# A change to a kernel

A Trainium2 kernel in raw Bass. Each change is traced through the code before it is run; then its result is given, and at the end why.

## The inputs

The reference program's inputs, by name, type and shape:

~~~text
L0_attn_x: float32 [2, 1024, 256]
L0_attn_W_K: float32 [16, 128, 256]
L0_attn_W_Q: float32 [16, 128, 256]
L0_attn_W_V: float32 [16, 128, 256]
L0_attn_W_O: float32 [256, 2048]
L0_ffn_router_weight: float32 [32, 256]
L0_ffn_e_score_correction_bias: float32 [32]
L0_ffn_gate_proj: float32 [32, 128, 256]
L0_ffn_up_proj: float32 [32, 128, 256]
L0_ffn_down_proj: float32 [32, 256, 128]
L0_ffn_shared_gate: float32 [256, 256]
L0_ffn_shared_up: float32 [256, 256]
L0_ffn_shared_down: float32 [256, 256]
~~~

## The kernel

This version passes the check below. Parts that the changes do not touch are left out, as marked.

~~~python
import concourse.bass as bass
import numpy as np
from concourse import mybir
from contextlib import ExitStack
F32 = mybir.dt.float32
F32R = mybir.dt.float32r
BF16 = mybir.dt.bfloat16
ALU = mybir.AluOpType
ACT = mybir.ActivationFunctionType
AX = mybir.AxisListType
P = 128
B, S, D = 2, 1024, 256
H, DH = 16, 128
E, I, SI = 32, 128, 256
G, TOPG, TOPK = 8, 4, 8
# ... lines 16 to 19 left out
ND = D // P
NT = S // P
NQ = 512
NC = S // NQ
BC = NQ // P
PAIRS = H // 2
EX = E + SI // I
# ... lines 27 to 36 left out
MIDDLE = """
# ... lines 38 to 56 left out
def items(order):
    return [(w[0], *(int(i) for i in w[1:].split(".")), *([0] * ("." not in w))) for w in order.split()]
PROJ = [(1, "q", 0), (1, "k", 0), (1, "q", 1), (1, "k", 1),
        (0, "q", 0), (0, "k", 0), (0, "q", 1), (0, "k", 1)] + [(None, "v", n) for n in range(NT // 2)]
NX = len(PROJ)
X_OWN = 4
ROWS = 2 * NT
TRS = 2 * (BC + NT)
BANKED = TRS + 2 * 2 * NC
NP = B * PAIRS
STATS, APPLY = 2 * BC + 1, BC + 4
TILES = 96
PT = TILES // 2
# ... lines 70 to 78 stand in the diff
TASKS = [("s", 0, NT), ("m", 0, PT), ("m", 1, PT), ("s", 1, NT)]
TAIL = 36
COMBINE = NT + PT + 6
YQ, XQ, GATHERS = 4, 4, 64
SCATTER_FROM, GATHER_FROM = 15, 15 + NT * TOPK // 2
def task(g):
    for what, b, n in TASKS:
        if g < n:
            return what, b, g
# ... lines 88 to 93 left out
def after_attention():
# ... lines 95 to 99 left out
    for n in range(TAIL):
        step = step_items(n)
        for at in (1, 3) if n < 12 else (2,):
            if extra:
                step.insert(at, extra.pop(0))
# ... lines 105 to 122 left out
START, PAIR, MIDDLE = items(START), items(PAIR), items(MIDDLE)
# ... lines 124 to 129 left out
def walk(order):
    count = {"TW": 0, "V": 0, "XYLMQJZ": 0}
    for kind, k, n in order:
# ... lines 133 to 141 left out
    return sum(kind in "XYLMQJZ" for kind, _, _ in order)
# ... lines 143 to 153 left out
def each_pair(engine, pair, unroll_from=NP, loop_to=NP):
    for first, end, order, x_before in RUNS:
        b = first // PAIRS
        if end - first == 1 or first >= unroll_from:
            for p in range(first, end):
                pair(b, p, order, (p - first) * NX + x_before)
        else:
            with engine.Fori(first, min(end, loop_to) if first < loop_to else end) as p:
                pair(b, p, order, (p - first) * NX + x_before)
            for p in range(loop_to, end) if first < loop_to else ():
                pair(b, p, order, (p - first) * NX + x_before)
def pow_count(q):
    return sum(5 if n in NEWTON else 1 for n in range(q))
def apply_count(q):
    return sum(BC if n in NEWTON else APPLY for n in range(q))
# ... lines 169 to 176 left out
def layer(nc, x, w_a, w_b, w_o, router, bias, experts, out):
    with ExitStack() as ctx:
        build(nc, ctx, x, w_a, w_b, w_o, router, bias, experts, out)
def build(nc, ctx, x, w_a, w_b, w_o, router, bias, experts, out):
    def sb(name, shape, dt=F32, until=ctx):
# ... lines 182 to 188 stand in the diff
    xT_lo = sb("xT_lo", [P, ND, B * S], F32R)
    ident, ident_bf = sb("ident", [P, P]), sb("ident_bf", [P, P], BF16)
    causal = sb("causal", [P, P], BF16)
    zero, neg_half = sb("zero", [P, 1]), sb("neg_half", [P, 1])
    xn = sb("xn", [P, NT, D])
# ... lines 194 to 196 left out
    raw_a, a_hi, a_lo = sb("raw_a", [P, 1024]), sb("a_hi", [P, 1024], F32R), sb("a_lo", [P, 1024], F32R)
# ... lines 198 to 200 left out
    rw, bias_bc = sb("router_w", [P, ND, E]), sb("bias_bc", [P, E])
    rw_hi, rw_lo = sb("router_hi", [P, ND, E], F32R), sb("router_lo", [P, ND, E], F32R)
# ... lines 203 to 222 left out
    expT_b1, counts_b1 = raw_a[0:E, :], raw_b[:, 0:(NT + 1) * E]
    with ExitStack() as attention:
        prob = [sb(f"prob{c}", [P, BC, NQ * (c + 1)], F32, attention) for c in range(NC)]
        pT_hi = [sb(f"pT_hi{n}", [P, NQ], F32R, attention) for n in range(3)]
        pT_lo = [sb(f"pT_lo{n}", [P, NQ], F32R, attention) for n in range(3)]
        split_to = [sb(f"split_to{n}", [P, 2 * GU + 2 * D], F32R, attention) for n in range(2)]
        raw = [sb(f"raw{n}", [P, GU + D], F32, attention) for n in range(2)]
# ... lines 230 to 237 left out
        raw_o = sb("raw_o", [P, 2, D], F32, attention)
        o_hi = [sb(f"o_hi{a}", [P, D], F32R, attention) for a in range(2)]
        o_lo = [sb(f"o_lo{a}", [P, D], F32R, attention) for a in range(2)]
        pL_hi, pL_lo = [sb(w, [P, 2 * P], F32R, attention) for w in ("pL_hi", "pL_lo")]
        z_hi, z_lo = [sb(w, [P, NQ], F32R, attention) for w in ("z_hi", "z_lo")]
    with ExitStack() as routing:
        sb("below_split", [P, 6 * S + 6 * NQ], F32, routing)
        room_b0 = [sb(f"room{n}", [P, S], F32, routing) for n in range(3)]
# ... lines 246 to 264 stand in the diff
    rooms = [[r[:, :] for r in room_b0], [r[:, :] for r in room_b1]]
    rank_parts = [[rooms[b][1][:, n * NQ:(n + 1) * NQ].rearrange("p (t g h) -> p t g h", g=G, h=G)
                   for n in range(2)] for b in range(B)]
    expT, counts = [expT_b0[:, :], expT_b1], [counts_b0[:, :], counts_b1]
# ... lines 269 to 273 left out
    ps_s = [ctx.enter_context(nc.psum_tensor(f"ps_s{n}", [P, S], F32)) for n in range(2)]
    ps_t = [ctx.enter_context(nc.psum_tensor(f"ps_t{n}", [P, NQ], F32)) for n in range(2)]
    ps_z = ctx.enter_context(nc.psum_tensor("ps_z", [P, NQ], F32))
    ps_x = ctx.enter_context(nc.psum_tensor("ps_x", [P, NQ], F32))
    ps_gu = [ps_s[n][:, 0:NQ] for n in range(2)]
    ps_xT = [ps_s[n][:, NQ:] for n in range(2)]
    ps_hT = ps_t[0][:, 0:D]
    ps_y = [ps_t[1][:, :], ps_z[:, :]]
    s_const, s_load = sem("const"), [sem(f"load{n}") for n in range(B * NT // 2)]
    s_in, s_router = sem("in"), sem("router")
    s_raw_a, s_raw_b = sem("raw_a"), sem("raw_b")
    s_raw_o = [sem(f"raw_o{a}") for a in range(2)]
    s_stats, s_pow, s_apply = sem("stats"), sem("pow"), sem("apply")
    s_a, s_b, s_v1 = sem("split_a"), sem("split_b"), sem("split_v1")
    s_o = [sem(f"split_o{a}") for a in range(2)]
    s_pool = sem("pool_hi")
    s_scores, s_max, s_exp = sem("scores"), sem("max"), sem("exp")
    s_bank, s_hi, s_bank_free = sem("bank"), sem("pT_hi"), sem("bank_free")
    s_pv = sem("pv")
    s_x, s_x_hi, s_x_free = sem("x"), sem("x_hi"), sem("x_free")
    s_z_hi, s_z_lo = sem("z_hi"), sem("z_lo")
    s_inv = sem("inv_sum")
    s_route, s_seen, s_slots, s_tables = sem("route"), sem("seen"), sem("slots"), sem("tables")
# ... lines 297 to 304 stand in the diff
    s_ys = [sem(f"ys{n}") for n in range(YQ)]
    s_yg, s_acc = [sem(f"yg{n}") for n in range(GATHERS)], sem("acc")
    s_need = sem("need")
    s_out = [sem(f"out{b}") for b in range(B)]
    EXP0, BANK0, PV0, X0, O0 = 2, 2, 3, 1, 1
    WS0, YS0 = 16, 16
# ... lines 311 to 317 left out
    X_TOKENS = X0 + X_LAST + count_of(LAST, ("Y", 2 * NC - 1, ND - 1)) + 1
    def y_done(b, t):
        return 2 * NT + b * TILES + t
    block = ctx.enter_context(nc.Block())
    @block.sync
    def _(sp):
        for n in range(B * NT // 2):
            b, t = divmod(2 * n, NT)
            sp.dma_start(acc[:, 2 * n:2 * n + 2, :],
                         x[b, t * P:(t + 2) * P, :].rearrange("(t p) d -> p t d", p=P))\
                .then_inc(s_load[n], 16)
# ... lines 329 to 412 stand in the diff
            sp.wait_ge(s_acc, b * NT * TOPK + done)
            sp.dma_start(out[b, t * P:(t + 2) * P, :].rearrange("(t p) d -> p t d", p=P),
                         acc[:, 2 * n:2 * n + 2, :]).then_inc(s_out[b], 16)
        for b in range(B):
            sp.wait_ge(s_out[b], 16 * NT // 2)
        for n in range(YQ):
            sp.wait_ge(s_ys[n], YS0 + 16 * B * PT // 2 // YQ)
    @block.gpsimd
    def _(pool):
# ... lines 422 to 427 left out
        for m in (ident, ident_bf):
            pool.affine_select(out=m[:, :], in_=m[:, :], compare_op=ALU.not_equal, fill=1.0,
                               base=0, pattern=[[-1, P]], channel_multiplier=1).then_inc(s_const, 1)
        pool.affine_select(out=causal[:, :], in_=causal[:, :], compare_op=ALU.is_ge, fill=MASKED,
# ... lines 432 to 435 left out
        def split(hi, lo, src, count, done):
            pool.tensor_tensor(hi, src, zero[:, 0:1].to_broadcast([P, src.shape[-1]]),
                               ALU.add).then_inc(s_pool, 1)
            pool.wait_ge(s_pool, count + 1)
            pool.tensor_tensor(lo, src, hi.bitcast(F32), ALU.subtract).then_inc(done, 1)
        def power(q):
            pool.wait_ge(s_stats, (q + 1) * STATS)
            k, own = q % 2, pow_count(q)
# ... lines 444 to 448 left out
            pool.wait_ge(s_pow, own + 1)
            pool.tensor_tensor(tmp[:, k, :], inv[:, k, :], inv[:, k, :], ALU.mult).then_inc(s_pow, 1)
            pool.wait_ge(s_pow, own + 2)
            pool.tensor_tensor(tmp2[:, k, :], tmp[:, k, :], var[:, k, :], ALU.mult).then_inc(s_pow, 1)
            pool.wait_ge(s_pow, own + 3)
            pool.tensor_scalar(tmp[:, k, :], tmp2[:, k, :], -0.5, 1.5, ALU.mult, ALU.add).then_inc(s_pow, 1)
            pool.wait_ge(s_pow, own + 4)
            pool.tensor_tensor(scale[:, k, :], inv[:, k, :], tmp[:, k, :], ALU.mult).then_inc(s_pow, 1)
        def split_a(count):
            for part in range(2):
                at = slice(part * 512, (part + 1) * 512)
# ... lines 460 to 489 left out
        pool.affine_select(out=tri[:, :], in_=tri[:, :], compare_op=ALU.is_gt, fill=0.0,
                           base=0, pattern=[[1, P]], channel_multiplier=-1).then_inc(s_const, 1)
        pool.affine_select(out=below[:, :, :], in_=below[:, :, :], compare_op=ALU.is_gt, fill=0.0,
                           base=0, pattern=[[1, E], [-1, E]], channel_multiplier=0).then_inc(s_const, 1)
        pool.affine_select(out=earlier[:, :, :], in_=earlier[:, :, :], compare_op=ALU.is_gt, fill=0.0,
                           base=0, pattern=[[1, G], [-1, G]], channel_multiplier=0).then_inc(s_const, 1)
        def split_v1(p, count, x_before):
            pool.wait_ge(s_x_free, x_before + X0)
            pool.wait_ge(s_pv, PV0 + p * TRS)
            split(flat(v_hi[1]), flat(v_lo[1]), flat(v_raw), count, s_v1)
        def split_o1(p, count):
# ... lines 501 to 510 stand in the diff
                xs[b], bass.IndirectOffsetOnAxis(ap=slots[b][:, t, k:k + 1], axis=0),
                xn[:, t, :], None).then_inc(s_xs[b], 16)
        def paced_scatters(p, values, done):
            for n, v in enumerate(values):
                pool.wait_ge(s_pv, PV0 + p * TRS + v)
                scatter(0, (p - PAIRS - 3) * 16 + done + n)
# ... lines 517 to 524 stand in the diff
                split_a(n)
                n += 2
                if order is MIDDLE:
                    power(2)
                    power(3)
                elif order is ROUTE:
# ... lines 531 to 543 stand in the diff
            dispatching = not early and p >= PAIRS + 3
            if dispatching:
                if p == PAIRS + 3:
                    pool.wait_ge(s_slots, 1)
                    pool.wait_ge(s_zeroed, 16 * B * PAIRS)
# ... lines 549 to 551 left out
            split(b_hi[:, :], b_lo[:, :], raw_b[:, :], n, s_b)
            if dispatching:
                paced_scatters(p, range(5, 13), 3)
            pool.wait_ge(s_raw_o[0], 16 * p + 32)
            pool.wait_ge(s_pv, PV0 + p * TRS + t_count(2, 0) + 1)
            split(o_hi[0][:, :], o_lo[0][:, :], raw_o[:, 0, :], n + 1, s_o[0])
# ... lines 558 to 566 stand in the diff
        def behind_task(g):
            pool.wait_ge(s_y, 2 * g + 2)
        def gather(b, i):
            t, k = gathered(i)
            n = (b * NT * TOPK + i) % GATHERS
            pool.indirect_dma_start(
                yg[n], None, xs[b],
                bass.IndirectOffsetOnAxis(ap=slots[b][:, t, k:k + 1], axis=0)).then_inc(s_yg[n], 16)
# ... lines 575 to 594 left out
    def _(pe):
        pe.sem_inc(s_pv, PV0)
        pe.wait_ge(s_const, 8)
        def three(to, w_hi, w_lo, m_hi, m_lo, start, stop, joins=False):
            pe.matmul(to, w_hi, m_hi, start=start, stop=False, skip_group_check=joins)
            pe.matmul(to, w_hi, m_lo, start=False, stop=False, skip_group_check=joins)
            return pe.matmul(to, w_lo, m_hi, start=False, stop=stop, skip_group_check=joins)
        def transpose_xn(q, d, bank):
            for t in range(BC):
                pe.wait_ge(s_apply, apply_count(q + 1) - BC + t + 1)
                last = pe.transpose(bank[:, t * P:(t + 1) * P],
                                    xn[:, q % NC * BC + t, d * P:(d + 1) * P], ident[:, :])
            last.then_inc(s_x, 1)
        def project(b, n, bank, weights):
            a, what, part = PROJ[n]
            if a == 1:
                pe.wait_ge(s_b, weights)
                w_hi, w_lo = b_hi, b_lo
            else:
                pe.wait_ge(s_a, weights)
                w_hi, w_lo = a_hi, a_lo
            if what == "v":
                for j in range(2):
                    t = b * S + (2 * part + j) * P
                    for d in range(ND):
                        m = slice(512 + d * 2 * DH, 512 + (d + 1) * 2 * DH)
                        last = three(bank[:, j * 2 * DH:(j + 1) * 2 * DH],
                                     xT_hi[:, d, t:t + P], xT_lo[:, d, t:t + P],
                                     w_hi[:, m], w_lo[:, m], d == 0, d == ND - 1)
            else:
                at = 0 if what == "q" else ND * DH
                t = b * S + part * NQ
                for d in range(ND):
                    w = slice(at + d * DH, at + (d + 1) * DH)
                    last = three(bank[:, :], w_hi[:, w], w_lo[:, w], xT_hi[:, d, t:t + NQ],
                                 xT_lo[:, d, t:t + NQ], d == 0, d == ND - 1)
            last.then_inc(s_x, 1)
        def scores(a, r, row, x_need):
# ... lines 633 to 635 left out
            to = ps_s[r % 2]
            pe.matmul(to[:, r * P:(r + 1) * P], ident_bf[:, :], causal[:, :], start=True, stop=False,
                      skip_group_check=True)
            for k0 in range(0, width(r), NQ):
                k1 = max(min(width(r), k0 + NQ), k0 + 2 * P)
                diagonal = k0 <= r * P < k1
                last = three(to[:, k0:k1], q_hi[a][:, q], q_lo[a][:, q], k_hi[a][:, k0:k1],
                             k_lo[a][:, k0:k1], not diagonal, True, diagonal)
            last.then_inc(s_scores, 1)
        def transpose(c, n, bank, use, rows):
            pe.wait_ge(s_bank_free, use + BANK0 - 1)
            pe.wait_ge(s_exp, rows + EXP0)
            for j in range(max(n - c * BC, 0), BC):
                last = pe.transpose(bank[:, j * P:(j + 1) * P], prob[c][:, j, n * P:(n + 1) * P],
                                    ident[:, :])
            last.then_inc(s_bank, 1)
        def times_v(a, c, n, t, t_use):
# ... lines 653 to 659 left out
            three(ps_z[:, q0:], v_hi[a][:, n, :], v_lo[a][:, n, :], m_hi, m_lo, n == 0,
                  n == (c + 1) * BC - 1).then_inc(s_pv, 1)
        def project_out(a, n, bank, use, chunk, weights):
            pe.wait_ge(s_bank_free, use + BANK0 - 1)
            pe.wait_ge(s_z_lo, chunk)
            pe.wait_ge(s_o[a], weights)
            for j in range(2):
                q = slice((2 * n + j) * P, (2 * n + j + 1) * P)
                last = three(bank[:, j * D:(j + 1) * D], z_hi[:, q], z_lo[:, q],
                             o_hi[a][:, :], o_lo[a][:, :], True, True)
            last.then_inc(s_bank, 1)
# ... lines 671 to 687 left out
        def logits(b, c, to):
            at = slice(b * S + c * NQ, b * S + (c + 1) * NQ)
            for d in range(ND):
                last = three(to[0:E, :], rw_hi[:, d, :], rw_lo[:, d, :], xT_hi[:, d, at],
                             xT_lo[:, d, at], d == 0, d == ND - 1)
            last.then_inc(s_x, 1)
        def transpose_scores(to, b):
            for t in range(NT):
                last = pe.transpose(to[:, t * E:(t + 1) * E], expT[b][:, t * P:(t + 1) * P],
                                    ident[0:E, 0:E])
            last.then_inc(s_x, 1)
        def count_ranks(b):
            pe.wait_ge(s_seen, b + 1)
            pe.matmul(ps_x[:, 0:NT * E], ones[:, :], seen[:, 0:NT, :].rearrange("p t e -> p (t e)"),
                      start=True, stop=False)
            pe.matmul(ps_x[:, 0:NT * E], tri[:, :], flat(chosen), start=False, stop=True)
            pe.matmul(ps_x[:, NT * E:(NT + 1) * E], ones[:, :], seen[:, NT, :],
# ... lines 705 to 711 stand in the diff
                word = pe.value_load(owners[b][0:1, w:w + 1], min_val=0, max_val=2 ** (WORD + 4) - 1)
                at_tile["word"], at_tile["expert"] = word, pe.snap(word & (E - 1))
            else:
                at_tile["expert"] = pe.snap(at_tile["expert"] + (at_tile["growth"] & 1), min_val=0,
                                            max_val=E - 1)
            at_tile["growth"] = at_tile["word"] >> (5 + n)
            return at_tile["expert"]
        def gate_up(g):
            what, b, i = task(g)
# ... lines 721 to 751 stand in the diff
            u = g - NT
            if u % 2 == 0:
                pe.wait_ge(s_xq[u // 2 % XQ], 16 * (u // 2 // XQ) + 16)
            for j in range(2):
                for d in range(ND):
                    at = (j * ND + d) * P
                    last = pe.transpose(ps_xT[u % 2][:, at:at + P],
                                        xq[u // 2 % XQ][:, u % 2 * 2 + j, d * P:(d + 1) * P], ident[:, :])
            last.then_inc(s_xT, 1)
        def transpose_h(g):
            if g == 0:
                pe.wait_ge(s_bank_free, BANK0 + NP * BANKED)
# ... lines 764 to 766 left out
            for j in range(2):
                last = pe.transpose(ps_hT[:, j * I:(j + 1) * I], h[g % 2][:, j * I:(j + 1) * I], ident[:, :])
            last.then_inc(s_hT, 1)
        def down(g):
            what, _, _ = task(g)
            if g == NTASK - 1:
                pe.wait_ge(s_hT_out, g + 1)
            if g == 0:
                pe.wait_ge(s_bank_free, BANK0 + NP * BANKED)
            elif g == 1:
                pe.wait_ge(s_z_lo, NP * 4)
# ... lines 778 to 781 left out
            for j in range(2):
                at = slice(j * I, (j + 1) * I)
                to = ps_y[g % 2][:, 0:D] if what == "s" else ps_y[g % 2][:, j * D:(j + 1) * D]
                last = pe.matmul(to, hT[g % 2][:, at], downs[g][j],
                                 start=what == "m" or j == 0, stop=what == "m" or j == 1)
                if what == "m":
# ... lines 788 to 794 stand in the diff
            elif kind == "B":
                transpose_h(g)
            elif kind == "C":
                down(g)
            elif kind == "E":
                transpose_rows(g)
        for kind, k, n, m in walk(START):
# ... lines 802 to 806 left out
            elif kind == "X":
                half = 1 if PROJ[k][1] != "v" and PROJ[k][2] == 1 or k >= X_OWN + 6 else 0
                pe.wait_ge(s_x_free, X0 + count_of(START, ("Y", half, ND - 1)) + 1)
# ... lines 810 to 814 left out
        def pair(b, p, order, x_before):
            then = 1 if order is MIDDLE else b
            for kind, k, n, m in walk(order):
                if kind in "XYLMQJZ":
                    pe.wait_ge(s_x_free, x_before + m + X0)
                if kind == "X":
                    own = k < X_OWN
                    project(b if own else then, k, ps_x,
                            p + 1 if own else 2 * (p + 1) + (1 if k < X_OWN + 4 else 2))
                elif kind == "Y":
                    transpose_xn(norm_of(order, k), n, ps_x)
                elif kind == "L":
                    logits(k, n, ps_x)
                elif kind == "M":
                    transpose_scores(ps_x, k)
                elif kind == "Q":
                    count_ranks(k)
                elif kind == "J":
                    pe.wait_ge(s_slots, k + 1)
                    turn(ps_x[0:NT * TOPK, 0:P], best[:, :, :].rearrange("p t k -> p (t k)"), P)
                elif kind == "Z":
                    turn(ps_x[0:1, 0:NT * TOPK], worst[k], NT * TOPK)
                elif kind in "ABCE":
                    moe(kind, k)
                else:
                    attend(kind, k, n, m, p, order, x_before)
        each_pair(pe, pair)
        for kind, g, _ in tail_items():
            moe(kind, g)
    @block.scalar
    def _(act):
        act.dma_start(raw_a[:, :], w_a[0]).then_inc(s_raw_a, 16)
# ... lines 847 to 849 left out
        def xn_high(half, d, bank, use):
            act.wait_ge(s_x, use + 1)
            act.activation(xT_hi[:, d, half * NQ:(half + 1) * NQ], bank[:, :],
                           ACT.Copy).then_inc(s_x_hi, 1)
        def project(n, bank, use):
            a, what, part = PROJ[n]
            act.wait_ge(s_x, use + 1)
            if what == "v":
# ... lines 858 to 860 left out
                act.activation(v_hi[0][:, t, :], src[:, 0], ACT.Copy).then_inc(s_x_hi, 1)
# ... lines 862 to 864 left out
            else:
                act.activation(k_hi[a][:, part * NQ:(part + 1) * NQ], bank[:, :],
                               ACT.Copy).then_inc(s_x_hi, 1)
# ... lines 868 to 873 left out
        def attend(kind, k, n, m, p):
# ... lines 875 to 879 left out
            elif kind == "T":
                t = t_count(k, n)
                act.wait_ge(s_bank, p * BANKED + m + 1)
                act.wait_ge(s_pv, p * TRS + t + PV0 - 2)
                j = max(n - c * BC, 0)
                to = pL_hi[:, P:] if j == BC - 1 else pT_hi[t % 3][:, j * P:]
                act.activation(to, ps_t[m % 2][:, j * P:], ACT.Copy).then_inc(s_hi, 1)
            elif kind == "V" and n == (c + 1) * BC - 1:
                act.wait_ge(s_pv, p * TRS + m + PV0 + 1)
                act.activation(z_hi[:, :], ps_z[:, :], ACT.Copy).then_inc(s_z_hi, 1)
        def load_rows(q):
# ... lines 891 to 893 left out
            act.dma_start(xq[q % XQ], xs[b][i * NQ:(i + 1) * NQ, :].rearrange("(t p) d -> p t d", p=P))\
                .then_inc(s_xq[q % XQ], 16)
        def rows_due(u):
            q = u // 2 + XQ
            if u % 2 == 0 or q >= B * PT // 2 or PT // 2 <= q < PT // 2 + XQ - 2:
                return []
            return range(PT // 2, q + 1) if q == PT // 2 + XQ - 2 else [q]
        def store_rows(q):
            b, i = divmod(q, PT // 2)
            act.wait_ge(s_y_out, 2 * q + 2)
            act.dma_start(xs[b][i * NQ:(i + 1) * NQ, :].rearrange("(t p) d -> p t d", p=P),
                          yq[q % YQ].rearrange("p (t d) -> p t d", d=D)).then_inc(s_ys[q % YQ], 16)
        def moe(kind, g):
            what, b, i = task(g)
            u = g - NT
            if kind == "A":
                act.wait_ge(s_gu, g + 1)
# ... lines 911 to 913 left out
                if g == 0:
                    for q in range(XQ):
                        load_rows(q)
            elif kind == "B":
                act.wait_ge(s_hT, g + 1)
                if g >= 2:
                    act.wait_ge(s_y, 2 * g - 2)
                act.activation(hT[g % 2], ps_hT, ACT.Copy).then_inc(s_hT_out, 1)
                if 3 <= u <= B * PT + 1 and u % 2:
                    store_rows(u // 2 - 1)
            elif kind == "C" and what == "m":
                act.wait_ge(s_y, 2 * g + 2)
                q = u // 2
                if q >= YQ and u % 2 == 0:
                    act.wait_ge(s_ys[q % YQ], YS0 + 16 * (q // YQ))
# ... lines 929 to 937 stand in the diff
            bank = [ps_x, ps_z][(m or 0) % 2]
            if kind == "Y":
                xn_high(k, n, bank, m)
# ... lines 941 to 944 left out
        def pair(_, p, order, x_before):
            for kind, k, n, m in walk(order):
                if kind == "X":
                    project(k, ps_x, x_before + m)
                elif kind == "Y":
                    xn_high(k, n, ps_x, x_before + m)
                elif kind == "L":
                    act.wait_ge(s_x, x_before + m + 1)
                    act.activation(expT[k][:, n * NQ:(n + 1) * NQ], ps_x[0:E, :], ACT.Exp,
                                   scale=-1.0).then_inc(s_x_hi, 1)
                elif kind == "M":
                    act.wait_ge(s_x, x_before + m + 1)
                    act.activation(flat(score), ps_x[:, 0:NT * E], ACT.Copy).then_inc(s_x_hi, 1)
                elif kind == "Q":
                    act.wait_ge(s_x, x_before + m + 1)
                    act.activation(counts[k], ps_x[:, 0:(NT + 1) * E], ACT.Copy).then_inc(s_x_hi, 1)
                elif kind == "J":
                    act.wait_ge(s_x, x_before + m + 1)
                    act.activation(worst_by[k], ps_x[0:NT * TOPK, 0:P], ACT.Copy).then_inc(s_x_hi, 1)
                elif kind == "Z":
                    act.wait_ge(s_x, x_before + m + 1)
                    act.activation(worst_row[k], ps_x[0:1, 0:NT * TOPK], ACT.Copy).then_inc(s_x_hi, 1)
                elif kind in "ABCE":
                    moe(kind, k)
                elif kind in "RTVW":
                    attend(kind, k, n, m, p)
        each_pair(act, pair)
        for kind, g, _ in tail_items():
# ... lines 973 to 975 left out
    def _(dve):
        dve.sem_inc(s_bank_free, BANK0)
        dve.sem_inc(s_x_free, X0)
        def norm(q, stage):
# ... lines 980 to 982 left out
            if stage < 2:
                own = q * STATS
                for t in range(2 * stage, 2 * stage + 2):
                    dve.bn_stats(stats[:, k, t, :], acc[:, tile + t, :]).then_inc(s_stats, 1)
                if stage == 1:
                    dve.wait_ge(s_stats, own + BC)
                    for t in range(BC):
                        dve.bn_aggr(mv[:, k, t, :], stats[:, k, t, :]).then_inc(s_stats, 1)
                    dve.wait_ge(s_stats, own + 2 * BC)
# ... lines 992 to 994 left out
            if stage == 2:
                own = apply_count(q)
                dve.wait_ge(s_pow, pow_count(q + 1))
                if q not in NEWTON:
                    dve.tensor_tensor(tmp[:, k, :], inv[:, k, :], inv[:, k, :],
                                      ALU.mult).then_inc(s_apply, 1)
                    dve.wait_ge(s_apply, own + 1)
                    dve.tensor_tensor(tmp2[:, k, :], tmp[:, k, :], var[:, k, :],
                                      ALU.mult).then_inc(s_apply, 1)
                    dve.wait_ge(s_apply, own + 2)
                    dve.tensor_scalar(tmp[:, k, :], tmp2[:, k, :], -0.5, 1.5, ALU.mult, ALU.add)\
                        .then_inc(s_apply, 1)
                    dve.wait_ge(s_apply, own + 3)
                    dve.tensor_tensor(scale[:, k, :], inv[:, k, :], tmp[:, k, :],
                                      ALU.mult).then_inc(s_apply, 1)
                    dve.wait_ge(s_apply, own + 4)
            for t in range(2 * stage - 4, 2 * stage - 2):
                dve.tensor_scalar(xn[:, q % NC * BC + t, :], acc[:, tile + t, :], mv[:, k, t, 0:1],
                                  scale[:, k, t:t + 1], ALU.subtract, ALU.mult).then_inc(s_apply, 1)
        def xn_low(half, d, bank, use):
            at = slice(half * NQ, (half + 1) * NQ)
            dve.wait_ge(s_x_hi, use + 1)
            dve.tensor_tensor(xT_lo[:, d, at], bank[:, :], xT_hi[:, d, at].bitcast(F32),
                              ALU.subtract).then_inc(s_x_free, 1)
        def project(n, bank, use):
            a, what, part = PROJ[n]
            dve.wait_ge(s_x_hi, use + 1)
            if what == "v":
                src = bank[:, :].rearrange("p (t a h) -> p a t h", t=2, a=2)
                t = slice(2 * part, 2 * part + 2)
                dve.tensor_tensor(v_lo[0][:, t, :], src[:, 0], v_hi[0][:, t, :].bitcast(F32),
                                  ALU.subtract).then_inc(s_x_free, 1)
            elif what == "q":
                at = slice(part * NQ, (part + 1) * NQ)
                dve.scalar_tensor_tensor(q_lo[a][:, at], bank[:, :], DH ** -0.5,
                                         q_hi[a][:, at].bitcast(F32), ALU.mult,
                                         ALU.subtract).then_inc(s_x_free, 1)
            else:
                at = slice(part * NQ, (part + 1) * NQ)
                dve.tensor_tensor(k_lo[a][:, at], bank[:, :], k_hi[a][:, at].bitcast(F32),
                                  ALU.subtract).then_inc(s_x_free, 1)
# ... lines 1036 to 1039 left out
        def attend(kind, k, n, m, b, p):
# ... lines 1041 to 1045 left out
            elif kind == "T":
                t = t_count(k, n)
                j = max(n - c * BC, 0)
                hi = pL_hi[:, P:] if j == BC - 1 else pT_hi[t % 3][:, j * P:]
                lo = pL_lo[:, P:] if j == BC - 1 else pT_lo[t % 3][:, j * P:]
                dve.wait_ge(s_hi, p * TRS + t + 1)
                dve.tensor_tensor(lo, ps_t[m % 2][:, j * P:], hi.bitcast(F32),
                                  ALU.subtract).then_inc(s_bank_free, 1)
                if n == 0:
                    dve.reciprocal(inv_sum[:, c, :], row_sum[:, c, :]).then_inc(s_inv, 1)
            elif kind == "V" and n == (c + 1) * BC - 1:
                dve.wait_ge(s_z_hi, p * 4 + k + 1)
                dve.tensor_tensor(z_lo[:, :], ps_z[:, :], z_hi[:, :].bitcast(F32),
                                  ALU.subtract).then_inc(s_z_lo, 1)
            elif kind == "W":
                dve.wait_ge(s_bank, p * BANKED + m + 1)
                dve.wait_ge(s_inv, p * 4 + k + 1)
                for j in range(2):
                    q = 2 * n + j
                    to = acc[:, b * NT + c * BC + q, :]
                    last = dve.scalar_tensor_tensor(
                        to, ps_t[m % 2][:, j * D:(j + 1) * D], inv_sum[:, c, q:q + 1],
                        to, ALU.mult, ALU.add)
                last.then_inc(s_bank_free, 1)
# ... lines 1070 to 1078 left out
        def route(b, stage):
# ... lines 1080 to 1093 left out
            elif stage == 2:
                step(dve.tensor_tensor(group[:, :, :], group[:, :, :], pair_a[:, :, :], ALU.max))
                ready()
                step(dve.tensor_tensor(group[:, :, :], group[:, :, :], pair_b[:, :, :], ALU.max))
            elif stage == 3:
                if b == 0:
                    for n in range(2):
                        dve.wait_ge(s_ws[n], 16 * (EX // 2) + WS0)
                    dve.wait_ge(s_zeroed, 16 * B * PAIRS)
                above, level = rank_parts[b]
                other = group[:, :, :].unsqueeze(2).to_broadcast([P, NT, G, G])
                this = group[:, :, :].unsqueeze(3).to_broadcast([P, NT, G, G])
                step(dve.tensor_tensor(above, other, this, ALU.is_gt),
                     dve.tensor_tensor(level, other, this, ALU.is_equal))
            elif stage == 4:
# ... lines 1109 to 1143 left out
        def dispatch(b, stage):
# ... lines 1145 to 1180 left out
            elif stage < 13:
# ... lines 1182 to 1184 left out
                same, part = [r.rearrange("p (t k e) -> p t k e", k=TOPK, e=E) for r in room[0:2]]
# ... lines 1186 to 1193 left out
            else:
# ... lines 1195 to 1202 left out
                if stage == 18:
# ... lines 1204 to 1212 left out
                    dve.tensor_tensor(owners[b][:, :], bits[:, :],
                                      owner[:, :].rearrange("p (w i) -> p w i", i=WORD)[:, :, 0],
                                      ALU.add).then_inc(s_tables, 1)
        written = {}
        def last_write(b, t, signal, count):
            if (b, t) in written:
                dve.wait_ge(*written[b, t])
            written[b, t] = signal, count
        def moe(kind, g):
            what, b, i = task(g)
# ... lines 1223 to 1231 left out
            elif kind == "C" and what == "s":
                if g == 0:
                    dve.wait_ge(s_bank_free, BANK0 + NP * BANKED)
                dve.wait_ge(s_y, 2 * g + 2)
                last_write(b, i, s_y_add, b * NT + i + 1)
# ... lines 1237 to 1245 stand in the diff
            dve.wait_ge(s_yg[at % GATHERS], 16 * (at // GATHERS) + 16)
            last_write(b, t, s_acc, at + 1)
            to = acc[:, b * NT + t, :]
            dve.scalar_tensor_tensor(to, yg[at % GATHERS], ck[b][:, t, k:k + 1], to,
                                     ALU.mult, ALU.add).then_inc(s_acc, 1)
        for kind, k, n, m in walk(START):
# ... lines 1252 to 1262 left out
        def pair(b, p, order, x_before):
            for kind, k, n, m in walk(order):
                if kind == "N":
                    if n == 0 and order is LAST and k >= NC:
                        use = count_of(order, ("W", k, 1)) + 1
                        dve.wait_ge(s_bank_free, BANK0 + p * BANKED + use)
                    if n == 2 and order is LAST and k == NC:
                        dve.wait_ge(s_xs[0], 16 * NT * TOPK)
                    norm(norm_of(order, k), n)
                elif kind == "X":
                    project(k, ps_x, x_before + m)
                elif kind == "Y":
                    xn_low(k, n, ps_x, x_before + m)
                elif kind == "L":
                    dve.wait_ge(s_x_hi, x_before + m + 1)
                    part = expT[k][:, n * NQ:(n + 1) * NQ]
                    dve.tensor_scalar(part, part, 1.0, None, ALU.add).then_inc(s_x_free, 1)
                elif kind == "M":
                    dve.wait_ge(s_x_hi, x_before + m + 1)
                    dve.reciprocal(flat(score), flat(score)).then_inc(s_x_free, 1)
                elif kind == "G":
                    route(k, n)
                elif kind == "K":
                    dispatch(k, n)
                elif kind == "Q":
                    dve.wait_ge(s_x_hi, x_before + m + 1)
                    dve.tensor_tensor(rooms[k][0][:, 0:E * NT].rearrange("p (e j) -> p e j", j=NT),
                                      counts[k][:, NT * E:].unsqueeze(2).to_broadcast([P, E, NT]),
                                      thr[:, :].unsqueeze(1).to_broadcast([P, E, NT]),
                                      ALU.is_gt).then_inc(s_x_free, 1)
                elif kind == "J":
                    dve.wait_ge(s_x_hi, x_before + m + 1)
                    dve.tensor_reduce(worst[k], worst_by[k], AX.X, ALU.min).then_inc(s_x_free, 1)
                elif kind == "Z":
                    dve.wait_ge(s_x_hi, x_before + m + 1)
                    step(dve.tensor_reduce(worst_of[k], worst_row[k].rearrange("p (t k) -> p k t", k=TOPK),
                                           AX.X, ALU.min))
                    ready()
                    dve.tensor_scalar(need[k][:, :], worst_of[k], -1.0, BIG,
                                      ALU.mult, ALU.add).then_inc(s_x_free, 1)
                elif kind in "ABCE":
                    moe(kind, k)
                else:
                    attend(kind, k, n, m, b, p)
        each_pair(dve, pair)
        for kind, k, n in tail_items():
# ... lines 1309 to 1312 left out
def kernel(**inputs):
# ... lines 1314 to 1322 left out
    second = [w[1::2].reshape(PAIRS, P, ND * DH) for w in (wq, wk)]
    v2 = wv.reshape(PAIRS, 2, P, ND, DH).transpose(0, 2, 3, 1, 4).reshape(PAIRS, P, ND * 2 * DH)
    wo = a["L0_attn_W_O"].reshape(D, H, DH).transpose(1, 2, 0)
    def shared(w):
# ... lines 1327 to 1349 left out
~~~

## The check

Each version is built for the chip and then run in the instruction-level simulator with its race detector on. The run must end, and the outputs must be finite and agree with the reference within bounds. A version can fail by a data race, a semaphore race, a deadlock, NaN or inf, wrong values, a read of memory that it has not written, or a refusal by the build. The simulator fills memory that was never written with NaN and refuses most reads of bytes that still belong to an earlier tile.

## Change 1, to the kernel above

~~~diff
--- before.py
+++ after.py
@@ -70,9 +70,9 @@
 WORD = 16
 BIG = 16384.0
 GU = 2 * ND * I
-RING, WC = 8, 2 * GU
-PRE, WITH_PRE = 6, 5
-PRE_LAST = EX - PRE * WITH_PRE
+RING, WC = 8, GU + D
+NSH = SI // I
+WITH_PRE = 5
 NEWTON = range(NC, B * NC + 2)
 NS = B * NT
 NTASK = NS + B * PT
@@ -182,7 +182,7 @@
         return until.enter_context(nc.sbuf_tensor(name, shape, dt))
     def sem(name):
         return ctx.enter_context(nc.semaphore("s_" + name))
-    ws = nc.dram_tensor("ws", [EX, P, 2 * GU], F32, kind="Internal").ap()
+    ws = nc.dram_tensor("ws", [NSH, P, 2 * GU], F32, kind="Internal").ap()
     xs = [nc.dram_tensor(f"xs_{b}", [TILES * P, D], F32, kind="Internal").ap() for b in range(B)]
     acc = sb("acc", [P, B * NT, D])
     xT_hi = sb("xT_hi", [P, ND, B * S], F32R)
@@ -246,19 +246,19 @@
         counts_b0 = sb("counts", [P, (NT + 1) * E], F32, routing)
         expT_b0 = sb("expT", [E, S], F32, routing)
     below_ring = sb("below_ring", [P, 12 * D])
-    ring_cols = sb("ring", [P, RING * WC], F32R)
-    down_cols = sb("ring_down", [P, RING * D])
-    ring_down = [down_cols[:, n * D:(n + 1) * D] for n in range(RING)]
+    ring_cols = sb("ring", [P, RING * WC])
     ring = [ring_cols[:, n * WC:(n + 1) * WC] for n in range(RING)]
-    later = sb("later", [P, 6 * D])
+    shared_gu = [sb(f"shared_gu{n}", [P, 2 * GU], F32R)[:, :] for n in range(NSH)]
+    shared_down = [sb(f"shared_down{n}", [P, D])[:, :] for n in range(NSH)]
+    later = sb("later", [P, 12 * D])
     with ExitStack() as routing:
         room_b1 = [sb(f"late_room{n}", [P, S], F32, routing) for n in range(3)]
-    yg = [sb(f"yg{n}", [P, D])[:, :] for n in range(24)]
+    yg = [sb(f"yg{n}", [P, D])[:, :] for n in range(20)]
     yg += [t[:, d, n * D:(n + 1) * D].bitcast(F32) for t in (xT_hi, xT_lo) for d in range(ND) for n in range(S // D)]
-    yg += [t[:, n * D:(n + 1) * D] for t, count in ((later, 6), (below_ring, 12), (raw_a, 4)) for n in range(count)]
+    yg += [t[:, n * D:(n + 1) * D] for t, count in ((later, 12), (below_ring, 12), (raw_a, 4)) for n in range(count)]
     yg += [xn[:, t, :] for t in range(NT)]
     xq = [sb(f"xq{n}", [P, 4, D])[:, :, :] for n in range(XQ)]
-    xs_hi, xs_lo = [[t[:, n * NQ:(n + 1) * NQ] for n in range(2)] for t in (a_hi, a_lo)]
+    xsT = [sb(f"xsT{n}", [P, NQ])[:, :] for n in range(2)]
     sg, h = [[sb(f"{w}{n}", [P, 2 * I])[:, :] for n in range(2)] for w in ("sg", "h")]
     hT = [sb(f"hT{n}", [P, 2 * I])[:, :] for n in range(2)]
     yq = [sb(f"yq{n}", [P, 4 * D])[:, :] for n in range(YQ)]
@@ -297,8 +297,8 @@
     s_zeroed, s_xs = sem("zeroed"), [sem(f"xs{b}") for b in range(B)]
     s_raw, s_pre = [sem(f"raw{n}") for n in range(2)], sem("pre_split")
     s_ws = [sem(f"ws{n}") for n in range(2)]
-    s_ring, s_w = [sem(f"ring{n}") for n in range(RING)], sem("weights")
-    s_xq, s_xT, s_xs_hi, s_xs_lo = [sem(f"xq{n}") for n in range(XQ)], sem("xT"), sem("xs_hi"), sem("xs_lo")
+    s_ring, s_w, s_shared = [sem(f"ring{n}") for n in range(RING)], sem("weights"), sem("shared")
+    s_xq, s_xT, s_xsT = [sem(f"xq{n}") for n in range(XQ)], sem("xT"), sem("xsT")
     s_gu, s_silu, s_h = sem("gu"), sem("silu"), sem("h")
     s_hT, s_hT_out = sem("hT"), sem("hT_out")
     s_y, s_y_out, s_y_add = sem("y"), sem("y_out"), sem("y_add")
@@ -329,84 +329,72 @@
         sp.dma_start(rw[:, :, :], router).then_inc(s_in, 16)
         sp.dma_start(bias_bc[:, :], bias.partition_broadcast(P)).then_inc(s_in, 16)
         for n in range(2):
-            sp.dma_start(raw[n][:, 0:GU], experts[n][:, 0:GU]).then_inc(s_raw[n], 16)
+            sp.dma_start(raw[n][:, 0:GU], experts[E + n][:, 0:GU]).then_inc(s_raw[n], 16)
             sp.sem_inc(s_ws[n], WS0)
         sp.wait_ge(s_const, CONSTS)
-        def store_split(e, p, k, last):
-            sp.wait_ge(s_pre, p * PRE + k + 1)
-            sp.dma_start(ws[e], split_to[k % 2][:, 0:2 * GU].bitcast(F32)).then_inc(s_ws[k % 2], 16)
-            if not last:
-                sp.dma_start(raw[k % 2][:, 0:GU], experts[e + 2][:, 0:GU]).then_inc(s_raw[k % 2], 16)
-        def pair(p, now, then, count, fill):
+        def store_split(k):
+            sp.wait_ge(s_pre, k + 1)
+            sp.dma_start(ws[k], split_to[k][:, 0:2 * GU].bitcast(F32)).then_inc(s_ws[k], 16)
+        def pair(p, now, then, storing, fill):
             sp.wait_ge(s_a, 2 * (p + 1))
             if then is not None:
                 sp.dma_start(raw_a[:, :], w_a[then]).then_inc(s_raw_a, 16)
-            if count:
-                store_split(p * PRE, p, 0, False)
+            if storing:
+                store_split(0)
             sp.wait_ge(s_o[1], p + O0)
             sp.dma_start(raw_o[:, 1, :], w_o[now * 2 + 1]).then_inc(s_raw_o[1], 16)
-            for k in range(1, min(count, 3)):
-                store_split(p * PRE + k, p, k, count < PRE and k >= count - 2)
+            if storing:
+                store_split(1)
             sp.wait_ge(s_b, p + 1)
             if then is not None:
                 sp.dma_start(raw_b[:, :], w_b[then]).then_inc(s_raw_b, 16)
             sp.wait_ge(s_o[0], p + 1)
             if then is not None:
                 sp.dma_start(raw_o[:, 0, :], w_o[then * 2]).then_inc(s_raw_o[0], 16)
-            for k in range(3, count):
-                store_split(p * PRE + k, p, k, count < PRE and k >= count - 2)
             if fill:
                 for rows in xs:
                     to = rows.rearrange("(i t p) d -> i p t d", i=PAIRS, p=P)[now]
                     sp.dma_start(to, flat(taken).unsqueeze(1).to_broadcast([P, TILES // PAIRS, D]))\
                         .then_inc(s_zeroed, 16)
         with sp.Fori(0, WITH_PRE) as i:
-            pair(i, i, i + 1, PRE, True)
+            pair(i, i, i + 1, False, True)
         for p in range(WITH_PRE, PAIRS):
-            pair(p, p, (p + 1) % PAIRS, PRE_LAST * (p == WITH_PRE), True)
+            pair(p, p, (p + 1) % PAIRS, p == WITH_PRE, True)
         with sp.Fori(0, PAIRS - 1) as i:
-            pair(PAIRS + i, i, i + 1, 0, False)
-        pair(NP - 1, PAIRS - 1, None, 0, False)
-        def relay(idx):
-            sp.wait_ge(s_ring[(idx - 2) % RING], 32 * (idx // RING) + 32)
+            pair(PAIRS + i, i, i + 1, False, False)
+        pair(NP - 1, PAIRS - 1, None, False, False)
+        def relay(e):
+            sp.wait_ge(s_ring[e % RING], 16 * (e // RING) + 16)
             sp.sem_inc(s_w, 1)
         def again(place):
-            slot = (-1 - place) % RING
-            loads = sum((idx - 2) % RING == slot for idx in range(2 + E))
-            sp.wait_ge(s_ring[slot], 32 * (loads + place // RING))
+            sp.wait_ge(s_ring[(-1 - place) % RING], 16 * (E // RING + place // RING))
             sp.sem_inc(s_w, 1)
-        def load(slot, which):
-            sp.dma_start(ring[slot].bitcast(F32), ws[which]).then_inc(s_ring[slot], 16)
-            sp.dma_start(ring_down[slot], experts[which][:, GU:]).then_inc(s_ring[slot], 16)
+        def load(e):
+            sp.dma_start(ring[e % RING], experts[e]).then_inc(s_ring[e % RING], 16)
         def until_done(b, e):
             until = sp.value_load(ends[b][0:1, e:e + 1], min_val=0, max_val=TILES)
             sp.wait_ge(s_y, until + y_done(b, 0))
-        for idx in range(2 + E):
-            if idx == 0:
-                sp.wait_ge(s_tables, 1)
-            elif idx == 2:
-                relay(1)
-                sp.wait_ge(s_pv, PV0 + NP * TRS)
-            elif RING <= idx < RING + 2:
-                sp.wait_ge(s_y, y_done(0, 0))
-            elif idx >= RING + 2:
-                until_done(0, idx - 2 - RING)
-            load((idx - 2) % RING, E + idx if idx < 2 else idx - 2)
-            if idx not in (0, 2):
-                relay(idx - 1)
-        relay(2 + E - 1)
+        sp.wait_ge(s_tables, 1)
+        for n in range(NSH):
+            sp.wait_ge(s_ws[n], WS0 + 16)
+            sp.dma_start(shared_gu[n].bitcast(F32), ws[n]).then_inc(s_shared, 16)
+            sp.dma_start(shared_down[n], experts[E + n][:, GU:]).then_inc(s_shared, 16)
+        sp.wait_ge(s_pv, PV0 + NP * TRS)
+        for e in range(E):
+            if e >= RING:
+                until_done(0, e - RING)
+            load(e)
+            if e > 0:
+                relay(e - 1)
+        relay(E - 1)
         for place in range(RING, E):
             if place == RING:
                 sp.wait_ge(s_tables, 2)
             until_done(1, E - 1 - (place - RING))
-            load((-1 - place) % RING, E - 1 - place)
+            load(E - 1 - place)
             if place > RING:
                 again(place - 1)
-        for n in range(2):
-            until_done(1, E - 1 - (E + n - RING))
-            load((-1 - E - n) % RING, E + n)
-            again(E + n - 1)
-        again(E + 1)
+        again(E - 1)
         for n in range(B * NT // 2):
             b, t = divmod(2 * n, NT)
             done = NT * TOPK - NT + t + 2
@@ -501,10 +489,9 @@
             pool.wait_ge(s_raw_o[1], 16 * p + 16)
             pool.wait_ge(s_bank, p * BANKED + 1)
             split(o_hi[1][:, :], o_lo[1][:, :], raw_o[:, 1, :], count, s_o[1])
-        def pre_split(p, k, count):
-            pool.wait_ge(s_raw[k % 2], 16 * (PRE // 2 * p + k // 2) + 16)
-            pool.wait_ge(s_ws[k % 2], 16 * (PRE // 2 * p + k // 2) + WS0)
-            split(split_to[k % 2][:, 0:GU], split_to[k % 2][:, GU:2 * GU], raw[k % 2][:, 0:GU], count, s_pre)
+        def pre_split(k, count):
+            pool.wait_ge(s_raw[k], 16)
+            split(split_to[k][:, 0:GU], split_to[k][:, GU:2 * GU], raw[k][:, 0:GU], count, s_pre)
         def scatter(b, i):
             t, k = divmod(i, TOPK)
             pool.indirect_dma_start(
@@ -517,8 +504,8 @@
         def pair(b, p, order, x_before):
             early = b == 0
             looped = not isinstance(p, int)
-            own = PRE if looped and early else PRE_LAST * (not looped and p == WITH_PRE)
-            n = (6 + PRE) * p + 5 if own else 6 * p + 5 + EX
+            own = not looped and p == WITH_PRE
+            n = 6 * p + 5 + (0 if looped or own else NSH)
             if order is not LAST:
                 pool.wait_ge(s_raw_a, 16 * p + 32)
                 pool.wait_ge(s_x, x_before)
@@ -531,13 +518,13 @@
                     power(4)
                     power(5)
                 if own:
-                    pre_split(p, 0, n)
+                    pre_split(0, n)
                     n += 1
             split_v1(p, n, x_before)
             split_o1(p, n + 1)
             n += 2
-            for k in range(1, min(own, 3)):
-                pre_split(p, k, n)
+            if own:
+                pre_split(1, n)
                 n += 1
             if order is LAST:
                 return
@@ -558,9 +545,6 @@
             n += 2
             if dispatching:
                 paced_scatters(p, range(14, 19), 11)
-            for k in range(3, own):
-                pre_split(p, k, n)
-                n += 1
         each_pair(pool, pair, PAIRS + 3, WITH_PRE)
         power(6)
         power(7)
@@ -705,7 +689,7 @@
                       start=True, stop=True).then_inc(s_x, 1)
         def turn(to, t, rows):
             pe.transpose(to, t, ident[0:rows, 0:rows]).then_inc(s_x, 1)
-        weights, downs, at_tile = {}, {}, {}
+        downs, at_tile = {}, {}
         def expert(b, j):
             w, n = divmod(j, WORD)
             if n == 0:
@@ -721,31 +705,35 @@
             if g < 2:
                 pe.wait_ge(s_exp, NP * ROWS + EXP0 - 1 + g)
             if what == "s":
-                if i == 0:
-                    pe.wait_ge(s_w, 2 if b == 0 else 2 + E + E - RING + 2)
+                if i == 0 and b == 0:
+                    pe.wait_ge(s_shared, 32 * NSH)
                 if i == 0 and b == 1:
                     pe.wait_ge(s_x_free, X_TOKENS)
-                weights[g] = ring[RING - 2:] if b == 0 else [ring[RING - 1], ring[RING - 2]]
-                downs[g] = ring_down[RING - 2:] if b == 0 else [ring_down[RING - 1], ring_down[RING - 2]]
+                downs[g] = shared_down
                 at = slice(b * S + i * P, b * S + (i + 1) * P)
-                rows = [[(xT_hi[:, d, at], xT_lo[:, d, at]) for d in range(ND)]] * 2
             else:
                 if i == 0:
                     pe.wait_ge(s_tables, b + 1)
                 first, second = expert(b, 2 * i), expert(b, 2 * i + 1)
                 at = [e & (RING - 1) if b == 0 else (e & (RING - 1)) * -1 + (RING - 1) for e in (first, second)]
-                weights[g] = [ring_cols[:, bass.ds(a * WC, WC)] for a in at]
-                downs[g] = [down_cols[:, bass.ds(a * D, D)] for a in at]
-                pe.wait_ge(s_w, second + (3 if b == 0 else 3 + E - RING))
-                pe.wait_ge(s_xs_lo, g - NT + 1)
-                cuts = [[slice((j * ND + d) * P, (j * ND + d + 1) * P) for d in range(ND)] for j in range(2)]
-                rows = [[(xs_hi[g % 2][:, c], xs_lo[g % 2][:, c]) for c in cut] for cut in cuts]
+                w = [ring_cols[:, bass.ds(a * WC, WC)] for a in at]
+                downs[g] = [part[:, GU:] for part in w]
+                pe.wait_ge(s_w, second + (1 if b == 0 else 1 + E - RING))
+                pe.wait_ge(s_xsT, g - NT + 1)
             for j in range(2):
-                hi, lo = [weights[g][j][:, at:at + GU].rearrange("p (m d i) -> p d m i", m=2, d=ND)
-                          for at in (0, GU)]
                 to = ps_gu[g % 2][:, j * 2 * I:(j + 1) * 2 * I].rearrange("p (m i) -> p m i", m=2)
-                for d in range(ND):
-                    last = three(to, *rows[j][d], hi[:, d], lo[:, d], d == 0, d == ND - 1)
+                if what == "s":
+                    hi, lo = [shared_gu[j][:, part:part + GU].rearrange("p (m d i) -> p d m i", m=2, d=ND)
+                              for part in (0, GU)]
+                    for d in range(ND):
+                        last = three(to, xT_hi[:, d, at], xT_lo[:, d, at], hi[:, d], lo[:, d],
+                                     d == 0, d == ND - 1)
+                else:
+                    both = w[j][:, 0:GU].rearrange("p (m d i) -> p d m i", m=2, d=ND)
+                    for d in range(ND):
+                        c = (j * ND + d) * P
+                        last = pe.matmul(to, xsT[g % 2][:, c:c + P], both[:, d], start=d == 0,
+                                         stop=d == ND - 1)
             last.then_inc(s_gu, 1)
         def transpose_rows(g):
             _, b, i = task(g)
@@ -788,7 +776,7 @@
                     last.then_inc(s_y, 1)
             if what == "s":
                 last.then_inc(s_y, 2)
-            del weights[g], downs[g]
+            del downs[g]
         def moe(kind, g):
             if kind == "A":
                 gate_up(g)
@@ -929,9 +917,8 @@
                 act.activation(yq[q % YQ][:, u % 2 * NQ:(u % 2 + 1) * NQ], ps_y[g % 2],
                                ACT.Copy).then_inc(s_y_out, 1)
             elif kind == "E":
-                act.wait_ge(s_xT, u + 1)
-                act.wait_ge(s_gu, g - 1)
-                act.activation(xs_hi[g % 2], ps_xT[u % 2], ACT.Copy).then_inc(s_xs_hi, 1)
+                if rows_due(u):
+                    act.wait_ge(s_xT, u + 1)
                 for q in rows_due(u):
                     load_rows(q)
         for kind, k, n, m in walk(START):
@@ -1237,9 +1224,9 @@
                 to = acc[:, b * NT + i, :]
                 dve.tensor_tensor(to, ps_y[g % 2][:, 0:D], to, ALU.add).then_inc(s_y_add, 1)
             elif kind == "E":
-                dve.wait_ge(s_xs_hi, u + 1)
-                dve.tensor_tensor(xs_lo[g % 2], ps_xT[u % 2], xs_hi[g % 2].bitcast(F32),
-                                  ALU.subtract).then_inc(s_xs_lo, 1)
+                dve.wait_ge(s_xT, u + 1)
+                dve.wait_ge(s_gu, g - 1)
+                dve.tensor_copy(xsT[g % 2], ps_xT[u % 2]).then_inc(s_xsT, 1)
         def combine(b, i):
             t, k = gathered(i)
             at = b * NT * TOPK + i
~~~

### Trace

1. Hunks in order.
   - Constants: `PRE`, `PRE_LAST` go. `WC` becomes `GU + D`, `NSH = SI // I` = 2, `WITH_PRE` = 5.
   - DRAM `ws` shrinks from EX blocks to 2.
   - SBUF: `ring` is plain F32 with gate, up and down joined; new `shared_gu`, `shared_down`, `xsT`; `later` doubles; `yg` has 20 own tiles.
   - Semaphores: `s_shared` and `s_xsT` are new; `s_xs_hi` and `s_xs_lo` go.
   - sync: `raw[n]` is loaded from `experts[E + n]`; `store_split(k)` runs only in pair 5; experts load straight into the ring; shared gate and up weights load from `ws`.
   - gpsimd: `pre_split(k, count)` only in pair 5; a new start value for `n`.
   - tensor: routed gate/up is one F32 matmul per d; the shared one keeps `three`.
   - scalar and vector: kind "E" becomes one vector copy into `xsT`.

2. Constants. GU = 2·2·128 = 512, so WC = 512 + 256 = 768, RING = 8, E = 32, EX = 32 + 256/128 = 34. The line `EX = E + SI // I` stays. No printed line still uses `PRE` or `PRE_LAST`.

3. Space per partition. Before: ring 8·1024·4 = 32768, down 8192, `later` 6144, own `yg` 24576; total 71680. After: ring 24576, `shared_gu` 8192, `shared_down` 2048, `later` 12288, `yg` 20480, `xsT` 4096; total 71680. The sums are equal, so these hunks add no space. The `yg` list counts 20 + 16 + 12 + 12 + 4 + 8 = 72, enough for GATHERS = 64.

4. Where do the new shared tiles lie? `shared_gu` begins 24576 bytes after the ring's start, which is where old slots 6 and 7 lay. `shared_down` begins at 32768, where the old `down_cols` slots 0 and 1 lay. Sync loads it after `sp.wait_ge(s_tables, 1)` but before `sp.wait_ge(s_pv, PV0 + NP * TRS)`. Whether attention tensors reach those bytes is not worked out here, so this stays open.

5. Pool counting in `split`: each call increments `s_pool` once and then waits for `count + 1`. A pair has 6 splits: two in `split_a`, v1, o1, b, o0. For p = 0, n = 5; for p = 4, n = 29; for p = 5 (own), n = 35, with 8 splits. So p = 6 should start at 43, and 6·6 + 5 + 2 = 43. For p = 7: 47 + 2 = 49, again right. Inside pair 5 the order is split_a 35 and 36, pre_split(0) 37, v1 38, o1 39, pre_split(1) 40, then b 41 and o0 42.

6. Does a looped pair of the second batch lose NSH? The old expression gave `6 * p + 5 + EX` for looped with b = 1; the new one adds 0 for any looped pair. A `Fori` on gpsimd over p = 8..10 would then wait for a value two too low. Whether such a run exists depends on `RUNS`, which is left out. The text `dispatching = not early and p >= PAIRS + 3` compares p in Python whenever b = 1, which suggests integers there, but that is not proof. Open.

7. Pre-split chain. `raw[k]` gets one load, raising `s_raw[k]` to 16; `pool.wait_ge(s_raw[k], 16)` is met. `split` writes `split_to[k]`, raising `s_pre` to 1 and then 2. `store_split(k)` waits for `k + 1` and stores `ws[k]`, adding 16 to `s_ws[k]`. The pool's removed wait on `s_ws` guarded reuse of `split_to`; each half is now used once, so nothing is lost there.

8. Who else waits on `s_ws`? All increments after the change: `sp.sem_inc(s_ws[n], WS0)` gives 16, and one store per k gives 16. The final value of each is 32. The sync wait `sp.wait_ge(s_ws[n], WS0 + 16)` needs 32 and is met.
   The vector engine also waits, in `route`, stage 3, `if b == 0`: `dve.wait_ge(s_ws[n], 16 * (EX // 2) + WS0)`. No hunk alters that line; the vector hunks only touch kind "E". With EX = 34 it needs 16·17 + 16 = 288.

9. Was 288 right before? Old stores: five looped pairs of PRE = 6 give 30, then PRE_LAST = 4 in pair 5, total 34, 17 per parity. 17·16 + 16 = 288, so the wait was exact. Now 32 is the ceiling, and no further store is printed. The wait can never be met.

10. Is stage 3 reached for b = 0? Kind "G" calls `route(k, n)`. Stage 3 writes `above` and `level` and lies on the way to batch 0's ranks and slots. The vector queue is strict FIFO by the Trainium skill's PSUM page, so nothing behind the unmet wait runs. The gpsimd wait `pool.wait_ge(s_slots, 1)` at pair 11 and sync's `sp.wait_ge(s_tables, 1)` then starve. Could the stores come later to rescue it? `store_split` is called only from `pair(p, ..., p == WITH_PRE, True)` with p = 5, twice in all. No.

11. Remaining new accesses. `xsT` is written by `dve.tensor_copy` from PSUM after `s_xT` reaches u + 1, and after `s_gu` reaches g − 1, which covers the previous user g − 2. The tensor side waits for `s_xsT` at g − NT + 1, which is u + 1. In batch 1, u still follows g − NT, so the counts agree. F32 stationary and moving operands match in type. The ring waits agree: expert e needs `s_w` ≥ e + 1, since `relay(e)` is the (e+1)th increment; for batch 1, expert e = 23 needs 23 + 1 + 24 = 48, while E = 32 relays and `again` from place 8 (e = 23) onward must raise `s_w` past 32.

12. The last figure checks badly, so it is redone in order. In batch 1, `second` comes from `expert(b, ...)`, and loads run in place order, place = E − 1 − e. The old count of `3 + E - RING` used the same `second`, with the slot taken as `(e & 7) * -1 + 7`. So in batch 1 `e` names the place: place 8 needs 8 + 1 + 24 = 33, the first `again`, and place 31 needs 56 = 32 + 24. Both match.

13. Weighing. Steps 4 and 6 leave possible races open. Step 8 is certain on every schedule: a wait for 288 on semaphores that stop at 32, during batch 0's routing and ahead of all expert work. The forecast is a hang on the vector engine in `route` stage 3.

Verdict before the run: it deadlocks (chance of passing: 3 in 100).

### Result

The version deadlocked.

~~~text
DeadlockException: Deadlock detected!
simulate(): machine quiescent with 15 timeline(s) still parked — deadlock:
  The program has branches, so an instruction said to be still to come may never run.
  Core 0: DVE is stuck at I-18379 (EventSemaphore, just before kernel.py:1093): s_ws0 (Sem147) is 32 and must be >= 288. Everything found on this core that adds to it has run; SP I-115 (DMACopy, kernel.py:337) is the last in program order.
  Core 0: SP is stuck at I-20460 (FusedRegOps, just before kernel.py:353): s_split_o0 (Sem121) is 10 and must be >= 11. PL I-1313 (TensorTensor, kernel.py:428) would add 1, but comes 1 instruction after I-1311, where PL is stuck; 5 more instructions would add to it.
  Co
~~~

## Trying a fix

Step 8 found this: the message has DVE parked with s_ws0 at 32 against 288, and SP starves behind it. The threshold in `route` stage 3 must count one store per semaphore, `WS0 + 16`; that still orders the rank writes after the stores out of `split_to`.

~~~diff
--- before.py
+++ after.py
@@ -1086,5 +1086,5 @@
                 if b == 0:
                     for n in range(2):
-                        dve.wait_ge(s_ws[n], 16 * (EX // 2) + WS0)
+                        dve.wait_ge(s_ws[n], WS0 + 16)
                     dve.wait_ge(s_zeroed, 16 * B * PAIRS)
                 above, level = rank_parts[b]
~~~

Each `s_ws` semaphore reaches 32, exactly the new threshold, so DVE can go on to the ranks, slots and tables. The patch adds no space and no increment. The shut wait hid all later code: the pool start count for unrolled pairs, the new places of `shared_gu` and `later`, and the `xsT` handshake now run for the first time. The printed counts agree, so a pass is more likely than a second fault. Chance of passing: 80 in 100.

The patched version passed the check.

The run confirms the threshold of 32, and later code passed with it; no chip ran the patched version. The patch cures the fault and gives up nothing: DVE still waits for both completed stores. The forecast says "the pool start count for unrolled pairs" runs "for the first time"; false, since pairs 6 to 8 had already run when SP stopped. "SP starves behind it" is likely only, through left-out lines. No other printed wait needs mending.

## Why change 1 failed

A wait for at least a count ends only if the increments that can still arrive reach it. The rule comes from the code and the message. Before the change, the 34 stores divided evenly over two semaphores, 17 on each, so the wait ended exactly when the last store had completed in full. A chip would hang too; the Trainium skill's page on debugging hangs lists unsatisfiable semaphore waits as a cause (not run).

The trace in hindsight. The forecast was right. Step 8 decided it, and step 9's count of 17 per parity is exact. Step 10 is false where it says "`pool.wait_ge(s_slots, 1)` at pair 11 and sync's `sp.wait_ge(s_tables, 1)` then starve": SP stopped at p = 10 on `s_split_o0`, with PL still short of its 11th increment, so neither wait was reached. Step 11's "expert e = 23 needs 23 + 1 + 24 = 48" put an expert's number where the place belongs; step 12 corrects it to place 8 needing 33.

Step 4 stayed open and step 6 rested on left-out lines. The patched version keeps those parts of the change, and the simulator reported neither doubt as a fault.

To carry over. When a change alters the increments that a semaphore receives, find every engine's waits on that semaphore, including those in untouched lines, and recompute each threshold against the new total.
